# Attention phase: Q and K stacks regrouped by head dimension, with mask and maximum rows interleaved and the contraction cut to the rows in use

A Trainium2 kernel in raw Bass, reviewed for correctness before it was run.

## The reference

~~~python
import numpy as np
import jax
import jax.numpy as jnp
def _softmax(x, axis=-1):
    return jax.nn.softmax(x, axis=axis)
def _gelu(x):
    return jax.nn.gelu(x, approximate=True)
def _silu(x):
    return jax.nn.silu(x)
def _sigmoid(x):
    return jax.nn.sigmoid(x)
def _layernorm(x, axis=-1, eps=1e-05):
    m = jnp.mean(x, axis=axis, keepdims=True)
    v = jnp.var(x, axis=axis, keepdims=True)
    return (x - m) / jnp.sqrt(v + eps)
def _scatter_add(tgt, idx, src, axis=0):
    return tgt.at[idx].add(src)
def _segment_sum(src, seg, n):
    return jax.ops.segment_sum(src, seg, n)
kernel_name = 'mk_flamingo_gated_d2_seqx_r4_17af46'
def setup_inputs(seed: int=0):
    np.random.seed(seed)
    _w = jnp.asarray
    def _rec_inputs():
        import jax
        import jax.numpy as jnp
        _rk = jax.random.key(seed)
        x = -0.0002928 + 1 * jax.random.normal(jax.random.fold_in(_rk, 1), (8, 256, 512), jnp.float32)
        _lenS = 256 - jax.random.randint(jax.random.fold_in(_rk, 7), (8,), 0, max(1, 256 // 4) + 1, jnp.int32)
        _lenS2 = 256 - jax.random.randint(jax.random.fold_in(_rk, 8), (8,), 0, max(1, 256 // 4) + 1, jnp.int32)
        _ctx_2048P = jax.random.normal(jax.random.fold_in(_rk, 11), (8, 16, 512), jnp.float32)
        _ctx_2048c = jax.random.dirichlet(jax.random.fold_in(_rk, 511), 0.3 * jnp.ones((16,), jnp.float32), (8, 256))
        _ctx_2048t = jnp.einsum('bsk,bkd->bsd', _ctx_2048c, _ctx_2048P)
        _ctx_2048t = _ctx_2048t * jax.lax.rsqrt(jnp.mean(jnp.square(_ctx_2048t)) + 1e-12) * 0.953939
        ctx_2048 = -1.39393e-06 + 0.999914 * (_ctx_2048t + 0.3 * jax.random.normal(jax.random.fold_in(_rk, 611), (8, 256, 512), jnp.float32))
        fside_S2_0 = -0.00337071 + 1.01897 * jax.random.normal(jax.random.fold_in(_rk, 13), (256,), jnp.float32)
        _validS = jnp.arange(256)[None, :] < _lenS[:, None]
        _validS2 = jnp.arange(256)[None, :] < _lenS2[:, None]
        _causal = jnp.tril(jnp.ones((256, 256), dtype=bool))
        mask_Bx1x2048_fk1 = jnp.where(jnp.ones((8, 1, 512), dtype=bool), 1.0, 0.0).astype(jnp.float32)
        _g = jax.random.normal(jax.random.fold_in(_rk, 9001), (2, 2), jnp.float32)
        _g = jnp.sign(_g) * jnp.maximum(jnp.abs(_g), 1.0) + (_g == 0) * 1.0
        g_xattn = _g[0]
        g_ffn = _g[1]
        return (x, ctx_2048, fside_S2_0, mask_Bx1x2048_fk1, g_xattn, g_ffn)
    x, ctx_2048, fside_S2_0, mask_Bx1x2048_fk1, g_xattn, g_ffn = _rec_inputs()
    def _L0_xattn_setup():
        import math
        import jax, jax.numpy as jnp
        import numpy as np
        SIZE = 256
        HEADS = 16
        HEAD_DIM = SIZE // HEADS
        B, T, S = (2, 512, 512)
        NEG = 1000000.0
        key = jax.random.key(seed)
        ks = jax.random.split(key, 10)
        target = jax.random.normal(ks[0], (B, SIZE, T), dtype=jnp.float32)
        source = jax.random.normal(ks[1], (B, SIZE, S), dtype=jnp.float32)
        target_mask = (jax.random.uniform(ks[2], (B, 1, T)) > 0.1).astype(jnp.float32)
        source_mask = (jax.random.uniform(ks[3], (B, 1, S)) > 0.1).astype(jnp.float32)
        scale = 1.0 / math.sqrt(SIZE)
        Wq = jax.random.normal(ks[4], (SIZE, SIZE), dtype=jnp.float32) * scale
        Wk = jax.random.normal(ks[5], (SIZE, SIZE), dtype=jnp.float32) * scale
        Wv = jax.random.normal(ks[6], (SIZE, SIZE), dtype=jnp.float32) * scale
        bq = jax.random.normal(ks[7], (SIZE,), dtype=jnp.float32) * 0.01
        bk = jax.random.normal(ks[8], (SIZE,), dtype=jnp.float32) * 0.01
        bv = jax.random.normal(ks[9], (SIZE,), dtype=jnp.float32) * 0.01
        return {'target': target, 'source': source, 'target_mask': target_mask, 'source_mask': source_mask, 'Wq': Wq, 'bq': bq, 'Wk': Wk, 'bk': bk, 'Wv': Wv, 'bv': bv}
    _L0_xattn_all = _L0_xattn_setup()
    _L0_xattn_in = {k: v for k, v in _L0_xattn_all.items() if k in ('Wq', 'bq', 'Wk', 'bk', 'Wv', 'bv')}
    del _L0_xattn_all
    def _L0_ffn_setup():
        import jax, jax.numpy as jnp
        import numpy as np
        EPS = 1e-05
        def _quant_weight(w):
            scale = jnp.mean(jnp.abs(w)) + EPS
            wq = jnp.clip(jnp.round(w / scale), -1.0, 1.0) * scale
            return w + jax.lax.stop_gradient(wq - w)
        def _quant_act(x):
            scale = jnp.maximum(jnp.max(jnp.abs(x), axis=-1, keepdims=True), EPS) / 127.0
            xq = jnp.clip(jnp.round(x / scale), -128.0, 127.0) * scale
            return x + jax.lax.stop_gradient(xq - x)
        def bitlinear(x, w):
            return jnp.einsum('bsi,oi->bso', _quant_act(x), _quant_weight(w))
        key = jax.random.key(seed)
        k1, k2, k3, k4 = jax.random.split(key, 4)
        d_model, d_ff = (512, 2048)
        B, S = (4, 512)
        x = jax.random.normal(k1, (B, S, d_model), dtype=jnp.float32)
        w_gate = jax.random.normal(k2, (d_ff, d_model), dtype=jnp.float32) * 0.02
        w_up = jax.random.normal(k3, (d_ff, d_model), dtype=jnp.float32) * 0.02
        w_down = jax.random.normal(k4, (d_model, d_ff), dtype=jnp.float32) * 0.02
        return {'x': x, 'w_gate': w_gate, 'w_up': w_up, 'w_down': w_down}
    _L0_ffn_all = _L0_ffn_setup()
    _L0_ffn_in = {k: v for k, v in _L0_ffn_all.items() if k in ('w_gate', 'w_up', 'w_down')}
    del _L0_ffn_all
    def _L1_xattn_setup():
        import jax, jax.numpy as jnp
        import numpy as np
        key = jax.random.key(seed)
        ks = jax.random.split(key, 5)
        B, D, L, NH = (2, 256, 512, 8)
        H = D // NH
        return {'v': jax.random.normal(ks[0], (B, D, L), jnp.float32), 'k': jax.random.normal(ks[1], (H, L), jnp.float32) * 0.1, 'bias': jax.random.normal(ks[2], (D,), jnp.float32), 'x1': jax.random.normal(ks[3], (B, D, L), jnp.float32), 'x2': jax.random.normal(ks[4], (B, D, L), jnp.float32), 'num_heads': NH}
    _L1_xattn_all = _L1_xattn_setup()
    _L1_xattn_in = {k: v for k, v in _L1_xattn_all.items() if k in ('k',)}
    del _L1_xattn_all
    def _L1_ffn_setup():
        import jax, jax.numpy as jnp
        import numpy as np
        FP8_MAX = 448.0
        def _fp8_matmul(x2d, w):
            scale_x = jnp.maximum(jnp.max(jnp.abs(x2d)) / FP8_MAX, 1e-06)
            scale_w = jnp.maximum(jnp.max(jnp.abs(w)) / FP8_MAX, 1e-06)
            x8 = (x2d / scale_x).astype(jnp.float8_e4m3fn)
            w8 = (w / scale_w).astype(jnp.float8_e4m3fn)
            out = jnp.matmul(x8.astype(x2d.dtype), w8.astype(x2d.dtype).T)
            return out * (scale_x * scale_w)
        key = jax.random.key(seed)
        k1, k2, k3 = jax.random.split(key, 3)
        dim = 512
        B, S = (4, 512)
        x = jax.random.normal(k1, (B, S, dim), dtype=jnp.float32)
        std = 0.5 * dim ** (-0.5)
        w_fc = jax.random.normal(k2, (4 * dim, dim), dtype=jnp.float32) * std
        w_proj = jax.random.normal(k3, (dim, 4 * dim), dtype=jnp.float32) * std
        return {'x': x, 'w_fc': w_fc, 'w_proj': w_proj}
    _L1_ffn_all = _L1_ffn_setup()
    _L1_ffn_in = {k: v for k, v in _L1_ffn_all.items() if k in ('w_fc', 'w_proj')}
    del _L1_ffn_all
    return {'x': x, 'ctx_2048': ctx_2048, 'fside_S2_0': fside_S2_0, 'mask_Bx1x2048_fk1': mask_Bx1x2048_fk1, 'g_xattn': g_xattn, 'g_ffn': g_ffn, 'L0_xattn_Wq': _L0_xattn_in['Wq'], 'L0_xattn_bq': _L0_xattn_in['bq'], 'L0_xattn_Wk': _L0_xattn_in['Wk'], 'L0_xattn_bk': _L0_xattn_in['bk'], 'L0_xattn_Wv': _L0_xattn_in['Wv'], 'L0_xattn_bv': _L0_xattn_in['bv'], 'L0_ffn_w_gate': _L0_ffn_in['w_gate'], 'L0_ffn_w_up': _L0_ffn_in['w_up'], 'L0_ffn_w_down': _L0_ffn_in['w_down'], 'L1_xattn_k': _L1_xattn_in['k'], 'L1_ffn_w_fc': _L1_ffn_in['w_fc'], 'L1_ffn_w_proj': _L1_ffn_in['w_proj']}
def reference(x, ctx_2048, fside_S2_0, mask_Bx1x2048_fk1, g_xattn, g_ffn, L0_xattn_Wq, L0_xattn_bq, L0_xattn_Wk, L0_xattn_bk, L0_xattn_Wv, L0_xattn_bv, L0_ffn_w_gate, L0_ffn_w_up, L0_ffn_w_down, L1_xattn_k, L1_ffn_w_fc, L1_ffn_w_proj):
    import jax
    import jax.numpy as jnp
    def _L0_xattn_ref(target, source, target_mask, source_mask, Wq, bq, Wk, bk, Wv, bv):
        import math
        import jax, jax.numpy as jnp
        import numpy as np
        SIZE = 256
        HEADS = 16
        HEAD_DIM = SIZE // HEADS
        B, T, S = (2, 512, 512)
        NEG = 1000000.0
        b, _, t = target.shape
        s = source.shape[-1]
        q = jnp.einsum('oc,bct->bot', Wq, target) + bq[None, :, None]
        k = jnp.einsum('oc,bcs->bos', Wk, source) + bk[None, :, None]
        v = jnp.einsum('oc,bcs->bos', Wv, source) + bv[None, :, None]
        q = q.reshape(b, HEADS, HEAD_DIM, t)
        k = k.reshape(b, HEADS, HEAD_DIM, s)
        v = v.reshape(b, HEADS, HEAD_DIM, s)
        dot = jnp.einsum('bhdt,bhds->bhts', q, k) / math.sqrt(HEAD_DIM)
        mask = target_mask[:, :, :, None] * source_mask[:, :, None, :]
        dot = mask * dot - (1.0 - mask) * NEG
        amap = jax.nn.softmax(dot, axis=-1) * mask
        out = jnp.einsum('bhts,bhds->bhdt', amap, v)
        return out.reshape(b, HEADS * HEAD_DIM, t)
    def _L0_ffn_ref(x, w_gate, w_up, w_down):
        import jax, jax.numpy as jnp
        import numpy as np
        EPS = 1e-05
        def _quant_weight(w):
            scale = jnp.mean(jnp.abs(w)) + EPS
            wq = jnp.clip(jnp.round(w / scale), -1.0, 1.0) * scale
            return w + jax.lax.stop_gradient(wq - w)
        def _quant_act(x):
            scale = jnp.maximum(jnp.max(jnp.abs(x), axis=-1, keepdims=True), EPS) / 127.0
            xq = jnp.clip(jnp.round(x / scale), -128.0, 127.0) * scale
            return x + jax.lax.stop_gradient(xq - x)
        def bitlinear(x, w):
            return jnp.einsum('bsi,oi->bso', _quant_act(x), _quant_weight(w))
        gate = jax.nn.sigmoid(bitlinear(x, w_gate))
        up = bitlinear(x, w_up)
        h = gate * up
        return bitlinear(h, w_down)
    def _L1_xattn_ref(v, k, bias, x1, x2, num_heads):
        import jax, jax.numpy as jnp
        import numpy as np
        B, D, L = v.shape
        H = D // num_heads
        fft_size = 2 * L
        vr = v.reshape(B, H, num_heads, L)
        x1r = x1.reshape(B, H, num_heads, L)
        x2r = x2.reshape(B, H, num_heads, L)
        kv = vr[:, :, :, None, :] * x2r[:, :, None, :, :]
        k_f = jnp.fft.rfft(k.astype(jnp.float32), n=fft_size)
        y = jnp.fft.irfft(jnp.fft.rfft(kv, n=fft_size) * k_f[None, :, None, None, :], n=fft_size)[..., :L]
        skip = bias.astype(jnp.float32).reshape(H, num_heads)[None, :, :, None, None]
        y = y + kv * skip
        out = jnp.einsum('bhijl,bhil->bhjl', y, x1r)
        return out.reshape(B, D, L)
    def _L1_ffn_ref(x, w_fc, w_proj):
        import jax, jax.numpy as jnp
        import numpy as np
        FP8_MAX = 448.0
        def _fp8_matmul(x2d, w):
            scale_x = jnp.maximum(jnp.max(jnp.abs(x2d)) / FP8_MAX, 1e-06)
            scale_w = jnp.maximum(jnp.max(jnp.abs(w)) / FP8_MAX, 1e-06)
            x8 = (x2d / scale_x).astype(jnp.float8_e4m3fn)
            w8 = (w / scale_w).astype(jnp.float8_e4m3fn)
            out = jnp.matmul(x8.astype(x2d.dtype), w8.astype(x2d.dtype).T)
            return out * (scale_x * scale_w)
        shape = x.shape
        x2d = x.reshape(-1, shape[-1])
        h = _fp8_matmul(x2d, w_fc)
        h = jnp.square(jax.nn.relu(h))
        out = _fp8_matmul(h, w_proj)
        return out.reshape(*shape[:-1], -1)
    x = x + jnp.tanh(g_xattn[0]) * _L0_xattn_ref(_layernorm(x, axis=-1), ctx_2048, mask_Bx1x2048_fk1, mask_Bx1x2048_fk1, L0_xattn_Wq, L0_xattn_bq, L0_xattn_Wk, L0_xattn_bk, L0_xattn_Wv, L0_xattn_bv)
    x = x + jnp.tanh(g_ffn[0]) * _L0_ffn_ref(_layernorm(x, axis=-1), L0_ffn_w_gate, L0_ffn_w_up, L0_ffn_w_down)
    x = x + jnp.tanh(g_xattn[1]) * _L1_xattn_ref(_layernorm(x, axis=-1), L1_xattn_k, fside_S2_0, ctx_2048, ctx_2048, 8)
    x = x + jnp.tanh(g_ffn[1]) * _L1_ffn_ref(_layernorm(x, axis=-1), L1_ffn_w_fc, L1_ffn_w_proj)
    return x
_drawn_inputs = setup_inputs
def setup_inputs(seed=0):
    import zlib
    import numpy as np
    out = dict(_drawn_inputs(seed))
    spreads = {'g_ffn': (-1.0, 0.6)}
    factors = {'L0_xattn_bq': 64.0, 'L0_xattn_bk': 64.0, 'L0_xattn_bv': 39.736, 'L0_ffn_w_gate': 5.656}
    for name, (base, spread) in spreads.items():
        noise = np.random.default_rng([zlib.crc32(name.encode()), seed]).standard_normal(out[name].shape)
        drawn = base * np.exp(spread * noise) if base else spread * noise
        out[name] = jnp.asarray(drawn.astype(out[name].dtype))
    for name, factor in factors.items():
        out[name] = (out[name] * factor).astype(out[name].dtype)
    return out
~~~

## The kernel before

This version passed the check below.

Parts that the change does not touch are left out, as marked.

~~~python
from contextlib import ExitStack
import concourse.bass as bass
from concourse import mybir
F32 = mybir.dt.float32
BF16 = mybir.dt.bfloat16
ALU = mybir.AluOpType
ACT = mybir.ActivationFunctionType
AX = mybir.AxisListType
P = 128
B = 8
C = 256
L = 512
CT = C // P
LT = L // P
ROWT = B * CT
HEADS, HD = 16, 16
UH = 8
NEG = 1.0e6
FF = 2048
MAGIC = 1.5 * 2.0 ** 23
QEPS = 1e-5
LN_EPS = 1e-5
Q_PART = (0, 0, 1, 1, 0, 2)
K_PART = (0, 1, 0, 1, 2, 0)
BLOCKS = len(Q_PART)
MASK_ROW = BLOCKS * HD
MAX_ROW = MASK_ROW + BLOCKS
EXTRA = BLOCKS + 2
def batch_loads(b, par):
    return 16 * (b - par) + 32
def slot_loads(b, par):
    return (2 * BLOCKS + 2) * (8 * (b - par) + 16)
class Core:
    pass
def row_stats(core, t):
    core.nc.vector.bn_stats(core.bn[:, bass.ds(t, 1), :], core.X[:, bass.ds(t, 1), :]).then_inc(core.stats_step, 1)
LN_STEPS = ROWT + 7
def ln_vector(core, dve, r):
# ... lines 39 to 58 left out
def phase_project(core, ctx, A):
    nc, X = core.nc, core.X
    RING = 3
    with ExitStack() as free:
        def sb(name, shape, dt):
            return free.enter_context(nc.sbuf_tensor(name, shape, dt))
        def sem(name):
            return ctx.enter_context(nc.semaphore(name))
# ... lines 67 to 88 left out
        ps = free.enter_context(nc.psum_tensor("ps_a", [P, 8, L], F32))
# ... lines 90 to 106 left out
        QS, KS = 0, 1
        def nth(b, s):
            return 2 * b + (1 if s == KS else 2)
        with nc.Block() as block:
            @block.sync
            def _(sp):
# ... lines 113 to 118 left out
                def load_mask(b):
                    if b >= 2:
                        sp.wait_ge(f_ready, nth(b - 2, QS))
                    sp.dma_start(mb[:, b % 2, 0, :], A["mask"][b].to_broadcast([P, L])).then_inc(mb_loaded[b % 2], 16)
                def load_weights(b):
                    if b >= 2:
# ... lines 125 to 137 left out
                sp.dma_start(m8[:, 0, :], A["mask"].rearrange("b a l -> (b a) l")).then_inc(m_loaded, 16)
                for i, n in ((1, "wkT"), (2, "wvT")):
                    sp.dma_start(w[:, i], A[n].rearrange("(k p) o -> p k o", p=P)).then_inc(w_loaded, 16)
                for i in range(4):
                    sp.dma_start(core.X[:, 4 * i:4 * i + 4], A["x"][2 * i:2 * i + 2]
                                 .rearrange("b (ct p) l -> p (b ct) l", p=P)).then_inc(core.x_loaded[i], 16)
                    if i == 0:
                        load_ctx(0)
                        sp.dma_start(bias[:, 0, :], A["bq"]).then_inc(s_loaded, 16)
                        sp.dma_start(bias[:, 1, :], A["bk"]).then_inc(s_loaded, 16)
                        sp.dma_start(bv[:], A["bv"].unsqueeze(0).to_broadcast([P, C])).then_inc(s_loaded, 16)
                        sp.dma_start(ms[:], A["mask_cols"]).then_inc(s_loaded, 16)
                        sp.dma_start(core.gates[:, 0:2], A["g_xattn"].unsqueeze(0).to_broadcast([P, 2]))\
                            .then_inc(g_loaded, 16)
                        sp.dma_start(core.gates[:, 2:4], A["g_ffn"].unsqueeze(0).to_broadcast([P, 2]))\
                            .then_inc(g_loaded, 16)
                        sp.dma_start(core.ident[:], A["ident"]).then_inc(c_loaded, 16)
                sp.dma_start(w[:, 0], A["wqT"].rearrange("(k p) o -> p k o", p=P)).then_inc(q_loaded, 16)
                load_mask(0)
                load_ctx(1)
# ... lines 158 to 161 left out
                for b in range(B):
                    store_parts(b, KS)
                    if b + RING < B:
                        load_ctx(b + RING)
                    store_parts(b, QS)
                    if b + 2 < B:
                        load_mask(b + 2)
                        load_weights(b + 2)
                    store_values(b)
                    if b == 1:
                        sp.wait_ge(rows_ready, 2)
                        sp.dma_start(core.mask_q, rows8[:, 0]).then_inc(rows_stored, 16)
                        sp.dma_start(core.mask_k, rows8[:, 1]).then_inc(rows_stored, 16)
                sp.wait_ge(rows_stored, 32)
                for p in range(2):
                    sp.wait_ge(qk_stored[p], 96 * (B // 2))
                    sp.wait_ge(v_stored[p], 16 * (B // 2))
            @block.gpsimd
            def _(pool):
                n = [0]
                def step(ins):
                    ins.then_inc(split_step, 1)
                    n[0] += 1
                    pool.wait_ge(split_step, n[0])
                nc.gpsimd.memset(vp[:, :, :, :, HD:HD + 1], 1.0).then_inc(consts_set, 1)
                pool.wait_ge(m_loaded, 16)
                step(nc.gpsimd.tensor_scalar(m8[:, 1, :], m8[:, 0, :], -1.0, NEG, ALU.add, ALU.mult))
                for side in range(2):
                    src = m8[:, side, :]
                    step(nc.gpsimd.tensor_copy(part8[:, side, 0, :], src))
                    step(nc.gpsimd.tensor_tensor(r8[:, 2 * side, :], src, part8[:, side, 0, :], ALU.subtract))
                    step(nc.gpsimd.tensor_copy(part8[:, side, 1, :], r8[:, 2 * side, :]))
                    step(nc.gpsimd.tensor_tensor(part8[:, side, 2, :], r8[:, 2 * side, :], part8[:, side, 1, :],
                                                 ALU.subtract))
                    for j, part_j in enumerate((Q_PART, K_PART)[side]):
                        step(nc.gpsimd.tensor_copy(rows8[:, side, j, :], part8[:, side, part_j, :]))
                    nc.gpsimd.memset(rows8[:, side, BLOCKS:EXTRA, :], float(side)).then_inc(rows_ready, 1)
                def rest1(b, s):
                    pool.wait_ge(p1_ready, nth(b, s))
# ... lines 201 to 245 left out
            def _(pe):
# ... lines 247 to 255 left out
                def queries(b):
                    pe.wait_ge(xn_ready, CT * (b + 1))
                    if b == 0:
                        pe.wait_ge(q_loaded, 16)
# ... lines 260 to 282 left out
                pe.wait_ge(wrun_ready, B + 2)
                nc.tensor.matmul(ps[:, 0, 0:3], ones[:], wrun[:], start=True, stop=True).then_inc(wtot_ready, 1)
            @block.vector
            def _(dve):
# ... lines 287 to 358 left out
def phase_attention(core, ctx, A):
    nc, X = core.nc, core.X
    DW = UH * L // P
    with ExitStack() as free:
        def sb(name, shape, dt):
            return free.enter_context(nc.sbuf_tensor(name, shape, dt))
        def sem(name):
            return ctx.enter_context(nc.semaphore(name))
        Q = sb("q_stack", [P, 4, UH, L], BF16)
        K = sb("k_stack", [P, 4, UH, L], BF16)
        V = sb("v_all", [P, 2, LT, HEADS, HD + 1], F32)
        mb = sb("mb_b", [P, 2, L], F32)
        pr = sb("probs", [P, 2, 4, L], F32)
        mneg = sb("mneg", [P, 2, LT, UH], F32)
        mm16 = sb("mm16", [P, 2, LT, 2 * UH], BF16)
        mrow = sb("mrow", [2 * UH, L], BF16)
        odd = sb("odd_heads", [P, 2, L], F32)
        den = sb("den", [P, 2, DW], F32)
        inv = sb("inv", [P, 2, DW], F32)
        inv_all = sb("inv_all", [P, 2, L], F32)
        num = sb("num", [P, 2, L], F32)
        S = free.enter_context(nc.psum_tensor("ps_s", [P, 4, L], F32))
        M = free.enter_context(nc.psum_tensor("ps_m", [P, 3, L], F32))
        O = free.enter_context(nc.psum_tensor("ps_o", [P, L], F32))
        RT = M[:, 2, :].bitcast(BF16)
        wc = sb("w_sweep2", [P, 2, 3, L], F32)
        wc_loaded = [sem(f"wc2_loaded{n}") for n in range(2)]
        w_rounded, w_clipped, w_ternary = sem("w_rounded"), sem("w_clipped"), sem("w_ternary")
        gate_ready, o_cleared = sem("gated_mask"), sem("o_cleared")
        zeroed = [sem(f"zeroed{i}") for i in range(4)]
        qk_loaded = [sem(f"qk_loaded{i}") for i in range(4)]
        v_loaded = [sem(f"v_loaded{i}") for i in range(2)]
        m_placed = [sem(f"m_placed{i}") for i in range(2)]
        max_mm, max_red = sem("max_mm"), sem("max_red")
        m_parts, m_split, m_turned, mrow_ready = sem("m_parts"), sem("m_split"), sem("m_turned"), sem("mrow_ready")
        scores_done, exp_done, pv_step, u_ready = (sem(n) for n in ("scores_done", "exp_done", "pv_step", "u_ready"))
        den_out, den_placed, num_placed, inv_out, all_placed = ([sem(n + str(i)) for i in range(2)] for n in (
            "den_out", "den_placed", "num_placed", "inv_out", "all_placed"))
        inv_ready, w_ready, att_ready, x_updated = (sem(n) for n in ("inv_ready", "w_ready", "att_ready", "x_updated"))
        STEPS = 2 * LT
        TILES = UH * LT
        EACH = TILES // STEPS
        HALF = TILES // 2
        STATS_STEP, DEN_STEP, TURN_STEP = 2, 4, 4
        TURN_SLOT = EACH * (TURN_STEP + 1)
        LOADS = 16 * (2 * BLOCKS + 2)
        def tiles(k, more, more2):
            js = range(EACH * k, EACH * (k + 1))
            return [(1, HALF + j, j) if j < HALF else (2, j - HALF, j) for j in js if (more, more2)[j // HALF]]
        def bank(j):
            return (j if j < TURN_SLOT else j + 1) % 3
        def over_batches(eng, batch):
            batch(0, 0, True, False)
            with eng.Fori(0, (B - 2) // 2) as i:
                batch(2 * i + 1, 1, False, False)
                batch(2 * i + 2, 0, False, False)
            batch(B - 1, 1, False, True)
        with nc.Block() as block:
            @block.sync
            def _(sp):
                def load_unit(b, slot, h, fresh=False):
                    for blk in range(BLOCKS):
                        for dst, src, part in ((Q, core.q_parts, Q_PART[blk]), (K, core.k_parts, K_PART[blk])):
                            s = src[bass.ds(b, 1), part, h * P:(h + 1) * P, :]
                            sp.dma_start(dst[blk * HD:(blk + 1) * HD, slot],
                                         s.rearrange("a (h d) l -> d (a h) l", d=HD)).then_inc(qk_loaded[slot], 16)
                    if fresh:
                        sp.wait_ge(zeroed[slot], 2)
                    for dst, src in ((Q, core.mask_q), (K, core.mask_k)):
                        s = src[bass.ds(b, 1)].rearrange("a r l -> r a l").to_broadcast([EXTRA, UH, L])
                        sp.dma_start(dst[MASK_ROW:MASK_ROW + EXTRA, slot], s).then_inc(qk_loaded[slot], 16)
                def load_batch(b, par):
                    sp.dma_start(V[:, par].rearrange("p a h d -> p (a h d)"),
                                 core.v_rows[bass.ds(b, 1)].rearrange("a p n -> p (a n)")).then_inc(v_loaded[par], 16)
                    sp.dma_start(mb[:, par, :], A["mask"][bass.ds(b, 1), 0, :].to_broadcast([P, L]))\
                        .then_inc(v_loaded[par], 16)
                def load_weights(u, h):
                    sp.dma_start(wc[:, h], A["w3"][bass.ds(u, 1)].rearrange("a p m l -> p (a m) l"))\
                        .then_inc(wc_loaded[h], 16)
                def place_max(v, slot, h):
                    sp.wait_ge(mrow_ready, v + 1)
                    sp.dma_start(Q[MAX_ROW:MAX_ROW + 2, slot], mrow[:]).then_inc(m_placed[h], 16)
                load_unit(0, 0, 0, fresh=True)
                load_unit(0, 1, 1, fresh=True)
                load_batch(0, 0)
                load_weights(0, 0)
                load_weights(1, 1)
                sp.wait_ge(zeroed[2], 2)
                sp.wait_ge(zeroed[3], 2)
                place_max(0, 0, 0)
                def gather_den(u, h, b):
                    sp.wait_ge(u_ready, 2 * u + 2)
                    rows = core.den_rows[h].rearrange("(g two) l -> two g l", two=2)
                    sp.dma_start(rows[0], num[HD:P:32, h, :]).then_inc(den_out[h], 16)
                    sp.dma_start(rows[1], odd[HD:P:32, h, :]).then_inc(den_out[h], 16)
                    sp.wait_ge(den_out[h], 32 * (b + 1))
                    sp.dma_start(den[:, h, :], core.den_rows[h].rearrange("q (s n) -> (q s) n", n=DW))\
                        .then_inc(den_placed[h], 16)
                    for g in range(4):
                        sp.dma_start(num[32 * g + HD:32 * g + 32, h, :], odd[32 * g:32 * g + HD, h, :])\
                            .then_inc(num_placed[h], 16)
                def store_inv(u, h):
# ... lines 461 to 463 left out
                def spread_inv(h, b):
                    sp.wait_ge(inv_out[h], 16 * (b + 1))
                    sp.dma_start(inv_all[:, h, :], core.inv_rows[h].unsqueeze(1).to_broadcast([UH, HD, L]))\
                        .then_inc(all_placed[h], 16)
                def batch(b, par, first, last):
                    for h in range(2):
                        u = 2 * b + h
                        if not last:
                            if not first:
                                sp.wait_ge(scores_done, 2 * STEPS * (u - 1))
                            load_unit(b + 1, 2 * (1 - par) + h, h)
                        if not (first and h == 0):
                            gather_den(u - 1, 1 - h, b + h - 1)
# ... lines 477 to 490 left out
                            sp.wait_ge(w_ternary, 3 * u)
                            load_weights(u + 1, 1 - h)
                    if last:
                        gather_den(u, h, b)
                        store_inv(u, h)
                        spread_inv(h, b)
                over_batches(sp, batch)
            @block.gpsimd
            def _(pool):
                for slot in (1, 3):
                    nc.gpsimd.memset(Q[96:P, slot], 0.0).then_inc(zeroed[slot], 1)
                    nc.gpsimd.memset(K[96:P, slot], 0.0).then_inc(zeroed[slot], 1)
                pool.wait_ge(zeroed[1], 2)
                pool.wait_ge(zeroed[3], 2)
                def batch(b, par, first, last):
                    for h in range(2):
                        u = 2 * b + h
                        if not (first and h == 0):
                            normalise(u - 1, 1 - h, 1 - par if h == 0 else par, b + h - 1)
                        if h == 0:
                            pool.wait_ge(v_loaded[par], batch_loads(b, par))
                            nc.gpsimd.tensor_tensor(mb[:, par, :], mb[:, par, :],
                                                    core.tanh_g[:, 0:1].to_broadcast([P, L]), ALU.mult)\
                                .then_inc(gate_ready, 1)
                            pool.wait_ge(gate_ready, b + 1)
# ... lines 516 to 541 left out
            def _(act):
                def rows_of_max(v, h, before):
                    act.wait_ge(m_turned, v + 1)
                    if not same(v, 0):
                        act.wait_ge(m_placed[1 - h], 16 * before)
                    nc.scalar.activation(mrow[:], RT[0:2 * UH, 0:L], ACT.Copy).then_inc(mrow_ready, 1)
                rows_of_max(0, 0, 0)
                def evacuate(u, h, G, bu):
# ... lines 550 to 556 left out
                def batch(b, par, first, last):
                    for h in range(2):
                        u = 2 * b + h
                        for k in range(STEPS):
                            n = STEPS * u + k
                            for slot in range(2):
                                act.wait_ge(scores_done, 2 * n + slot + 1)
                                if not (first and h == 0 and k < 2):
                                    act.wait_ge(pv_step, n - 1)
                                nc.scalar.activation(pr[:, k % 2, 2 * slot:2 * slot + 2, :],
                                                     S[:, 2 * slot:2 * slot + 2, :], ACT.Exp).then_inc(exp_done, 1)
                                if slot == 0 and k == 0 and not (first and h == 0):
                                    evacuate(u - 1, 1 - h, 1, b + h - 1)
                                if slot == 0 and k == LT:
                                    evacuate(u, h, 0, b)
                                if slot == 0 and k == TURN_STEP + 1 and not (last and h == 1):
                                    rows_of_max(u + 1, 1 - h, b + 1)
                            if 1 <= k <= 3:
# ... lines 575 to 581 left out
                over_batches(act, batch)
            @block.tensor
            def _(pe):
                def max_tile(v, slot, tile, j):
                    hd, tc = tile // LT, tile % LT
                    n = TILES * v + tile
                    if j == TURN_SLOT + 2:
                        pe.wait_ge(mrow_ready, v)
                    elif TURN_SLOT <= j < TURN_SLOT + 2:
                        pe.wait_ge(max_red, n - 1)
                    elif not (same(v, 0) and tile < 3):
                        pe.wait_ge(max_red, n - 2)
                    nc.tensor.matmul(M[:, bank(j), :], Q[:, slot, hd, tc * P:(tc + 1) * P], K[:, slot, hd, :],
                                     start=True, stop=True).then_inc(max_mm, 1)
                def turn_max(v, h, more):
                    pe.wait_ge(m_split, v + 1)
                    if more:
                        pe.wait_ge(max_red, TILES * v + HALF + TURN_SLOT - 2)
                    for tc in range(LT):
                        mm = nc.tensor.transpose(RT[0:2 * UH, tc * P:(tc + 1) * P], mm16[:, h, tc, :],
                                                 core.ident16[:])
                    mm.then_inc(m_turned, 1)
                def scores(u, slot4, k, pair, first):
                    n = STEPS * u + k
                    if k == 0 and not first:
                        pe.wait_ge(exp_done, 2 * n)
                    elif k > 0:
                        pe.wait_ge(exp_done, 2 * n + pair - 1)
                    for g in (2 * pair, 2 * pair + 1):
                        hd = 2 * g + k // LT
                        mm = nc.tensor.matmul(S[:, g, :], K[:, slot4, hd, (k % LT) * P:(k % LT + 1) * P],
                                              Q[:, slot4, hd, :], start=True, stop=True)
                    mm.then_inc(scores_done, 1)
                def pv(u, par, h, k):
                    G, sc = k // LT, k % LT
                    pe.wait_ge(exp_done, 2 * (STEPS * u + k) + 2)
                    if sc == 0:
                        pe.wait_ge(u_ready, 2 * u + G)
                    for g in range(4):
                        mm = nc.tensor.matmul(O[32 * g:32 * g + HD + 1, :], V[:, par, sc, h * UH + 2 * g + G, :],
                                              pr[:, k % 2, g, :], start=(sc == 0), stop=(sc == LT - 1))
                    mm.then_inc(pv_step, 1)
                pe.wait_ge(qk_loaded[0], LOADS)
                for tile in range(HALF):
                    max_tile(0, 0, tile, HALF + tile)
                for tile in range(HALF, TILES):
                    max_tile(0, 0, tile, tile - HALF)
                pe.wait_ge(qk_loaded[1], LOADS)
                for tile in range(HALF):
                    max_tile(1, 1, tile, HALF + tile)
                    if HALF + tile == TURN_SLOT - 1:
                        pe.wait_ge(o_cleared, 1)
                        turn_max(0, 0, True)
                def batch(b, par, first, last):
                    for h in range(2):
                        u = 2 * b + h
                        start = first and h == 0
                        more = not (last and h == 1)
                        slot4 = 2 * par + h
                        pe.wait_ge(m_placed[h], 16 * (b + 1))
                        for k in range(STEPS):
                            ts = tiles(k, more, not last)
                            def maxima(some):
                                for ahead, tile, j in some:
                                    if j == HALF:
                                        pe.wait_ge(qk_loaded[(slot4 + 2) % 4], slot_loads(b + 1, 1 - par))
                                    max_tile(u + ahead, (slot4 + ahead) % 4, tile, j)
                            scores(u, slot4, k, 0, start)
# ... lines 650 to 666 left out
            def _(dve):
                def reduce_tile(v, h, tile, j):
                    dve.wait_ge(max_mm, TILES * v + tile + 1)
                    nc.vector.tensor_reduce(mneg[:, h, tile % LT, tile // LT:tile // LT + 1], M[:, bank(j), :],
                                            AX.X, ALU.max, negate=True).then_inc(max_red, 1)
                def split_max(v, h, first):
                    dve.wait_ge(max_red, TILES * (v + 1))
                    if not first:
                        dve.wait_ge(m_turned, v - 1)
                    nc.vector.tensor_copy(mm16[:, h, :, 0:UH], mneg[:, h]).then_inc(m_parts, 1)
                    dve.wait_ge(m_parts, v + 1)
                    nc.vector.tensor_tensor(mm16[:, h, :, UH:2 * UH], mneg[:, h], mm16[:, h, :, 0:UH], ALU.subtract)\
                        .then_inc(m_split, 1)
                def invert(u, h, b):
                    dve.wait_ge(den_placed[h], 16 * (b + 1))
                    nc.vector.reciprocal(inv[:, h, :], den[:, h, :]).then_inc(inv_ready, 1)
                def statistics(u):
                    dve.wait_ge(x_updated, u + 1)
                    dve.wait_ge(core.x_loaded[0], 16)
                    row_stats(core, u)
                for slot in (0, 2):
                    nc.vector.memset(Q[96:P, slot], 0.0).then_inc(zeroed[slot], 1)
                    nc.vector.memset(K[96:P, slot], 0.0).then_inc(zeroed[slot], 1)
                nc.vector.memset(O[:], 0.0).then_inc(o_cleared, 1)
                for tile in range(HALF):
                    reduce_tile(0, 0, tile, HALF + tile)
                for tile in range(HALF, TILES):
                    reduce_tile(0, 0, tile, tile - HALF)
                split_max(0, 0, True)
                for tile in range(HALF):
                    reduce_tile(1, 1, tile, HALF + tile)
                def batch(b, par, first, last):
# ... lines 699 to 716 left out
KT = FF // P
NCH = FF // L
FP8_MAX = 448.0
GROUP = 8
NGRP = C // GROUP
# ... lines 722 to 733 left out
def phase_bitlinear(core, ctx, A):
    nc, X = core.nc, core.X
    with ExitStack() as free:
        def sb(name, shape, dt):
            return free.enter_context(nc.sbuf_tensor(name, shape, dt))
        def sem(name):
            return ctx.enter_context(nc.semaphore(name))
# ... lines 741 to 749 left out
        G = free.enter_context(nc.psum_tensor("ps_g", [P, 2, 2, L], F32))
        XTP = free.enter_context(nc.psum_tensor("ps_xt", [P, 2 * L], BF16))
        HTP = free.enter_context(nc.psum_tensor("ps_ht", [P, 2, 2 * L], BF16))
        D = free.enter_context(nc.psum_tensor("ps_d", [P, L], F32))
# ... lines 754 to 767 left out
        with nc.Block() as block:
# ... lines 769 to 876 left out
            def _(dve):
# ... lines 878 to 912 left out
                def chunk_max(t, par, c):
                    dve.wait_ge(h_ready, NCH * t + c + 1)
                    nc.vector.tensor_reduce(col(par, H0 + c), h[:, par, c * L:(c + 1) * L], AX.X, ALU.max,
                                            apply_absolute_value=True).then_inc(hmax_ready, 1)
                def statistics(t):
                    dve.wait_ge(xf_updated, t + 1)
# ... lines 919 to 962 left out
            def _(pool):
                def tile(t, par, first, last):
                    pool.wait_ge(d_taken, t + 1)
                    pool.wait_ge(xf_start, 1)
                    xt = X[:, bass.ds(t, 1), :]
                    nc.gpsimd.tensor_tensor(xt, xt, ds[:], ALU.add).then_inc(xf_updated, 1)
                over_tiles(pool, ROWT, tile)
def phase_longconv(core, ctx, A):
    nc, X, cT = core.nc, core.X, core.cT
    with ExitStack() as free:
        def sb(name, shape, dt):
            return free.enter_context(nc.sbuf_tensor(name, shape, dt))
        def sem(name):
            return ctx.enter_context(nc.semaphore(name))
        HALF = ROWT // 2
        NB = LT * B
# ... lines 979 to 981 left out
        T = sb("toeplitz_sb", [P, 2, L], F32)
# ... lines 983 to 990 left out
        Y = free.enter_context(nc.psum_tensor("ps_y", [P, 3, 2, L], F32))
        TP = free.enter_context(nc.psum_tensor("ps_turn", [P, 2, L], F32))
# ... lines 993 to 1002 left out
        def tile_of(i):
            return CT * (i % HALF) + i // HALF
        def columns(x, i):
            b, ct = i % HALF, i // HALF
            return x[:, :, b, ct * P:(ct + 1) * P]
# ... lines 1008 to 1014 left out
        with nc.Block() as block:
            @block.sync
            def _(sp):
                sp.dma_start(biasr[:], A["fside"].unsqueeze(0).to_broadcast([P, C])).then_inc(bias_loaded, 16)
                for g in range(NGRP):
                    par = g % 2
# ... lines 1021 to 1197 left out
SCALE_MIN = 1e-6
RING = 4
H_RING = 8
def phase_fp8_layer(core, ctx, A, out):
    nc, X = core.nc, core.X
    NRC = ROWT // 4
    XP = ROWT // 2
    HT = NRC * KT
    NP = HT // 2
    PER = KT // 2
    NZ = HT - 2
    FR = 3
    with ExitStack() as free:
        def sb(name, shape, dt):
            return free.enter_context(nc.sbuf_tensor(name, shape, dt))
        def sem(name):
            return ctx.enter_context(nc.semaphore(name))
# ... lines 1215 to 1229 left out
        PS = free.enter_context(nc.psum_tensor("ps_fp8", [P, 8, L], F32))
        TP = PS[:, 6:8, :].bitcast(BF16)
        D = PS[:, 4:8, :]
# ... lines 1233 to 1240 left out
        X_SCALES, Y_SCALES, OUT_SCALE = 4, 7, 11
# ... lines 1242 to 1258 left out
        with nc.Block() as block:
            @block.scalar
            def _(act):
# ... lines 1262 to 1266 left out
                def split_x(p):
# ... lines 1268 to 1272 left out
                    nc.scalar.activation(xv(p), src, ACT.Copy, scale=col(RX))
                    nc.scalar.activation(xa(p), src, ACT.Abs, scale=col(RX20)).then_inc(split, 1)
                def place_x8(p):
                    act.wait_ge(x8_turned, p + 1)
# ... lines 1277 to 1298 left out
                def split_y(j):
# ... lines 1300 to 1305 left out
                    nc.scalar.activation(yv(j), src, ACT.Square, scale=col(KI))
                    nc.scalar.activation(y_anchor[:, j % 2], src, ACT.Square, scale=col(K10)).then_inc(split, 1)
                def take_out(c, r):
                    act.wait_ge(h8_used, PER * (c + 1))
# ... lines 1310 to 1319 left out
            def _(pool):
                pool.wait_ge(mx_ready, 1)
                nc.gpsimd.partition_all_reduce(col(MA), col(MX), P, bass.bass_isa.ReduceOp.max).then_inc(all_ready, 1)
                pool.wait_ge(mx_ready, 2)
                nc.gpsimd.partition_all_reduce(col(ZA), col(ZM), P, bass.bass_isa.ReduceOp.max).then_inc(all_ready, 1)
                for c in range(NRC - 1):
                    for r in range(4):
# ... lines 1327 to 1376 left out
            def _(dve):
# ... lines 1378 to 1385 left out
                for p in range(XP):
                    dve.wait_ge(xn_ready, 2 * p + 2)
                    nc.vector.tensor_reduce(mx[:, p:p + 1], xn[:, 2 * p:2 * p + 2, :], AX.XY, ALU.max,
                                            apply_absolute_value=True).then_inc(mx_part, 1)
                dve.wait_ge(mx_part, XP)
                nc.vector.tensor_reduce(col(MX), mx[:, 0:XP], AX.X, ALU.max).then_inc(mx_ready, 1)
# ... lines 1392 to 1396 left out
                for p in range(XP):
# ... lines 1398 to 1402 left out
                    nc.vector.scalar_tensor_tensor(x8[:, p % 2, :], flat(xa(p)), FLOOR8, flat(xv(p)), ALU.max,
                                                   ALU.subtract, reverse1=True).then_inc(x8_ready, 1)
                for q in range(NP - 1):
                    dve.wait_ge(relu_done, q + 1)
# ... lines 1407 to 1422 left out
                for j in range(NP):
# ... lines 1424 to 1429 left out
                    nc.vector.scalar_tensor_tensor(h8[:, j % 4, :], y_anchor[:, j % 2], FLOOR8, yv(j), ALU.max,
                                                   ALU.subtract, reverse1=True).then_inc(h8_ready, 1)
                dve.wait_ge(h8_used, NP)
                for r in range(4):
# ... lines 1434 to 1436 left out
            def _(sp):
                for c in range(NRC):
                    for r in range(4):
# ... lines 1440 to 1442 left out
                        else:
                            sp.wait_ge(x_last, r + 1)
                        sp.dma_start(out[t // CT, (t % CT) * P:(t % CT + 1) * P], X[:, t, :]).then_inc(out_stored, 16)
                sp.wait_ge(out_stored, 16 * ROWT)
def build(nc, A, out):
    core = Core()
    core.nc = nc
    core.q_parts = nc.dram_tensor("q_parts", (B, 3, C, L), BF16, kind="Internal").ap()
    core.k_parts = nc.dram_tensor("k_parts", (B, 3, C, L), BF16, kind="Internal").ap()
    core.v_rows = nc.dram_tensor("v_rows", (B, P, LT * HEADS * (HD + 1)), F32, kind="Internal").ap()
    core.den_rows = nc.dram_tensor("den_rows", (2, UH, L), F32, kind="Internal").ap()
    core.inv_rows = nc.dram_tensor("inv_rows", (2, UH, L), F32, kind="Internal").ap()
    core.mask_q = nc.dram_tensor("mask_q", (B, EXTRA, L), BF16, kind="Internal").ap()
    core.mask_k = nc.dram_tensor("mask_k", (B, EXTRA, L), BF16, kind="Internal").ap()
    with ExitStack() as ctx:
        def sb(name, shape, dt):
            return ctx.enter_context(nc.sbuf_tensor(name, shape, dt))
        core.X = sb("X", [P, ROWT, L], F32)
        core.mean = sb("mean", [P, ROWT], F32)
        core.rstd = sb("rstd", [P, ROWT], F32)
        core.gates = sb("gates", [P, 4], F32)
        core.tanh_g = sb("tanh_g", [P, 4], F32)
        core.ident = sb("ident_sb", [P, P], F32)
        core.ident16 = sb("ident16", [P, P], BF16)
        columns = sb("columns", [P, 16], F32)
        core.warm, core.magic, core.down_gain = columns[:, 0:1], columns[:, 1:2], columns[:, 2:3]
        core.w_scale, core.w_recip = columns[:, 3:6], columns[:, 6:9]
        core.w8_scale, core.w8_max = columns[:, 9:11], columns[:, 11:13]
        core.bn = sb("bn", [P, ROWT, 6], F32)
        core.ln_tmp = sb("ln_tmp", [P, 4, ROWT], F32)
        core.stats_step, core.var_ready, core.std_ready = (ctx.enter_context(nc.semaphore(n)) for n in (
# ... lines 1474 to 1478 left out
        with ExitStack() as conv:
            core.cT = conv.enter_context(nc.sbuf_tensor("ctxT_sb", [P, LT, B, C], F32))
            core.cT_loaded = ctx.enter_context(nc.semaphore("cT_loaded"))
# ... lines 1482 to 1484 left out
def kernel(**inputs):
    import numpy as np
    import concourse.bacc as bacc
    from concourse.bass_utils import run_bass_kernel_spmd
    def arr(name):
        return np.ascontiguousarray(inputs[name])
    def columns(v):
        return np.ascontiguousarray(v.reshape(CT, P).T)
    def chunks(*names):
        w = [inputs[n].T.reshape(-1, P, inputs[n].shape[0]).transpose(1, 0, 2).reshape(P, -1, L) for n in names]
        return np.ascontiguousarray(np.stack(w, axis=2).transpose(1, 0, 2, 3))
    eye = np.eye(P, dtype=np.float32)
    kpad = np.pad(inputs["L1_xattn_k"], ((0, 0), (P - 1, 0)))
    toeplitz = np.stack([kpad[:, P - 1 - m:P - 1 - m + L] for m in range(P)], axis=1)
    arrays = {
        "x": arr("x"), "ctx": arr("ctx_2048"), "mask": arr("mask_Bx1x2048_fk1"), "g_xattn": arr("g_xattn"),
        "g_ffn": arr("g_ffn"), "bq": columns(inputs["L0_xattn_bq"]), "bk": columns(inputs["L0_xattn_bk"]),
        "mask_cols": np.ascontiguousarray(inputs["mask_Bx1x2048_fk1"].reshape(B, LT, P).transpose(2, 0, 1)),
        "bv": arr("L0_xattn_bv"),
        "wqT": np.ascontiguousarray(inputs["L0_xattn_Wq"].T), "wkT": np.ascontiguousarray(inputs["L0_xattn_Wk"].T),
        "wvT": np.ascontiguousarray(inputs["L0_xattn_Wv"].T),
        "w3": chunks("L0_ffn_w_gate", "L0_ffn_w_up", "L0_ffn_w_down"),
        "w8": np.ascontiguousarray(chunks("L1_ffn_w_fc", "L1_ffn_w_proj").transpose(0, 2, 1, 3).reshape(-1, P, L)),
        "ctxT": np.ascontiguousarray(inputs["ctx_2048"].transpose(2, 0, 1)),
        "fside": arr("fside_S2_0"), "toeplitz": toeplitz,
        "ident": eye,
    }
    nc = bacc.Bacc("TRN2", target_bir_lowering=False, num_devices=1)
    A = {n: nc.dram_tensor("in_" + n, a.shape, mybir.dt.from_np(a.dtype), kind="ExternalInput").ap()
         for n, a in arrays.items()}
    out = nc.dram_tensor("out", (B, C, L), F32, kind="ExternalOutput").ap()
# ... lines 1516 to 1519 left out
~~~

## The change

The stacked Q and K operands now keep, for each head dimension d, seven adjacent partitions: six bf16 part blocks and one extra row. Sixteen dimensions fill 112 partitions. The host permutes the output columns of Wq and Wk and their biases, so that the eight heads of one dimension lie together in DRAM and every load of a part block moves long contiguous runs. The extra rows are padded to sixteen in DRAM, so the loads fill every row the matmuls read. The zeroing memsets of the old tail rows and their semaphores can therefore go, and the matmuls contract over `0:ROWS`.

~~~diff
--- before.py
+++ after.py
@@ -22,11 +22,12 @@
 LN_EPS = 1e-5
 Q_PART = (0, 0, 1, 1, 0, 2)
 K_PART = (0, 1, 0, 1, 2, 0)
 BLOCKS = len(Q_PART)
-MASK_ROW = BLOCKS * HD
-MAX_ROW = MASK_ROW + BLOCKS
+STEP = BLOCKS + 1
+ROWS = STEP * HD
 EXTRA = BLOCKS + 2
+MAX_ROW = STEP * BLOCKS + BLOCKS
 def batch_loads(b, par):
     return 16 * (b - par) + 32
 def slot_loads(b, par):
     return (2 * BLOCKS + 2) * (8 * (b - par) + 16)
@@ -169,11 +170,13 @@
                         load_weights(b + 2)
                     store_values(b)
                     if b == 1:
                         sp.wait_ge(rows_ready, 2)
-                        sp.dma_start(core.mask_q, rows8[:, 0]).then_inc(rows_stored, 16)
-                        sp.dma_start(core.mask_k, rows8[:, 1]).then_inc(rows_stored, 16)
-                sp.wait_ge(rows_stored, 32)
+                        for side, dst in ((0, core.mask_q), (1, core.mask_k)):
+                            sp.dma_start(dst[:, 0:EXTRA], rows8[:, side]).then_inc(rows_stored, 16)
+                            for e in range(EXTRA, HD, 2):
+                                sp.dma_start(dst[:, e:e + 2], rows8[:, side, BLOCKS:EXTRA]).then_inc(rows_stored, 16)
+                sp.wait_ge(rows_stored, 2 * 16 * (1 + (HD - EXTRA) // 2))
                 for p in range(2):
                     sp.wait_ge(qk_stored[p], 96 * (B // 2))
                     sp.wait_ge(v_stored[p], 16 * (B // 2))
             @block.gpsimd
@@ -384,9 +387,8 @@
         wc = sb("w_sweep2", [P, 2, 3, L], F32)
         wc_loaded = [sem(f"wc2_loaded{n}") for n in range(2)]
         w_rounded, w_clipped, w_ternary = sem("w_rounded"), sem("w_clipped"), sem("w_ternary")
         gate_ready, o_cleared = sem("gated_mask"), sem("o_cleared")
-        zeroed = [sem(f"zeroed{i}") for i in range(4)]
         qk_loaded = [sem(f"qk_loaded{i}") for i in range(4)]
         v_loaded = [sem(f"v_loaded{i}") for i in range(2)]
         m_placed = [sem(f"m_placed{i}") for i in range(2)]
         max_mm, max_red = sem("max_mm"), sem("max_red")
@@ -415,19 +417,17 @@
             batch(B - 1, 1, False, True)
         with nc.Block() as block:
             @block.sync
             def _(sp):
-                def load_unit(b, slot, h, fresh=False):
+                def load_unit(b, slot, h):
                     for blk in range(BLOCKS):
                         for dst, src, part in ((Q, core.q_parts, Q_PART[blk]), (K, core.k_parts, K_PART[blk])):
                             s = src[bass.ds(b, 1), part, h * P:(h + 1) * P, :]
-                            sp.dma_start(dst[blk * HD:(blk + 1) * HD, slot],
-                                         s.rearrange("a (h d) l -> d (a h) l", d=HD)).then_inc(qk_loaded[slot], 16)
-                    if fresh:
-                        sp.wait_ge(zeroed[slot], 2)
+                            sp.dma_start(dst[blk:ROWS:STEP, slot],
+                                         s.rearrange("a (d h) l -> d (a h) l", d=HD)).then_inc(qk_loaded[slot], 16)
                     for dst, src in ((Q, core.mask_q), (K, core.mask_k)):
-                        s = src[bass.ds(b, 1)].rearrange("a r l -> r a l").to_broadcast([EXTRA, UH, L])
-                        sp.dma_start(dst[MASK_ROW:MASK_ROW + EXTRA, slot], s).then_inc(qk_loaded[slot], 16)
+                        s = src[bass.ds(b, 1)].rearrange("a r l -> r a l").to_broadcast([HD, UH, L])
+                        sp.dma_start(dst[BLOCKS:ROWS:STEP, slot], s).then_inc(qk_loaded[slot], 16)
                 def load_batch(b, par):
                     sp.dma_start(V[:, par].rearrange("p a h d -> p (a h d)"),
                                  core.v_rows[bass.ds(b, 1)].rearrange("a p n -> p (a n)")).then_inc(v_loaded[par], 16)
                     sp.dma_start(mb[:, par, :], A["mask"][bass.ds(b, 1), 0, :].to_broadcast([P, L]))\
@@ -436,16 +436,14 @@
                     sp.dma_start(wc[:, h], A["w3"][bass.ds(u, 1)].rearrange("a p m l -> p (a m) l"))\
                         .then_inc(wc_loaded[h], 16)
                 def place_max(v, slot, h):
                     sp.wait_ge(mrow_ready, v + 1)
-                    sp.dma_start(Q[MAX_ROW:MAX_ROW + 2, slot], mrow[:]).then_inc(m_placed[h], 16)
-                load_unit(0, 0, 0, fresh=True)
-                load_unit(0, 1, 1, fresh=True)
+                    sp.dma_start(Q[MAX_ROW:MAX_ROW + STEP + 1:STEP, slot], mrow[:]).then_inc(m_placed[h], 16)
+                load_unit(0, 0, 0)
+                load_unit(0, 1, 1)
                 load_batch(0, 0)
                 load_weights(0, 0)
                 load_weights(1, 1)
-                sp.wait_ge(zeroed[2], 2)
-                sp.wait_ge(zeroed[3], 2)
                 place_max(0, 0, 0)
                 def gather_den(u, h, b):
                     sp.wait_ge(u_ready, 2 * u + 2)
                     rows = core.den_rows[h].rearrange("(g two) l -> two g l", two=2)
@@ -496,13 +494,8 @@
                         spread_inv(h, b)
                 over_batches(sp, batch)
             @block.gpsimd
             def _(pool):
-                for slot in (1, 3):
-                    nc.gpsimd.memset(Q[96:P, slot], 0.0).then_inc(zeroed[slot], 1)
-                    nc.gpsimd.memset(K[96:P, slot], 0.0).then_inc(zeroed[slot], 1)
-                pool.wait_ge(zeroed[1], 2)
-                pool.wait_ge(zeroed[3], 2)
                 def batch(b, par, first, last):
                     for h in range(2):
                         u = 2 * b + h
                         if not (first and h == 0):
@@ -590,9 +583,10 @@
                     elif TURN_SLOT <= j < TURN_SLOT + 2:
                         pe.wait_ge(max_red, n - 1)
                     elif not (same(v, 0) and tile < 3):
                         pe.wait_ge(max_red, n - 2)
-                    nc.tensor.matmul(M[:, bank(j), :], Q[:, slot, hd, tc * P:(tc + 1) * P], K[:, slot, hd, :],
+                    nc.tensor.matmul(M[:, bank(j), :], Q[0:ROWS, slot, hd, tc * P:(tc + 1) * P],
+                                     K[0:ROWS, slot, hd, :],
                                      start=True, stop=True).then_inc(max_mm, 1)
                 def turn_max(v, h, more):
                     pe.wait_ge(m_split, v + 1)
                     if more:
@@ -608,10 +602,10 @@
                     elif k > 0:
                         pe.wait_ge(exp_done, 2 * n + pair - 1)
                     for g in (2 * pair, 2 * pair + 1):
                         hd = 2 * g + k // LT
-                        mm = nc.tensor.matmul(S[:, g, :], K[:, slot4, hd, (k % LT) * P:(k % LT + 1) * P],
-                                              Q[:, slot4, hd, :], start=True, stop=True)
+                        mm = nc.tensor.matmul(S[:, g, :], K[0:ROWS, slot4, hd, (k % LT) * P:(k % LT + 1) * P],
+                                              Q[0:ROWS, slot4, hd, :], start=True, stop=True)
                     mm.then_inc(scores_done, 1)
                 def pv(u, par, h, k):
                     G, sc = k // LT, k % LT
                     pe.wait_ge(exp_done, 2 * (STEPS * u + k) + 2)
@@ -683,11 +677,8 @@
                 def statistics(u):
                     dve.wait_ge(x_updated, u + 1)
                     dve.wait_ge(core.x_loaded[0], 16)
                     row_stats(core, u)
-                for slot in (0, 2):
-                    nc.vector.memset(Q[96:P, slot], 0.0).then_inc(zeroed[slot], 1)
-                    nc.vector.memset(K[96:P, slot], 0.0).then_inc(zeroed[slot], 1)
                 nc.vector.memset(O[:], 0.0).then_inc(o_cleared, 1)
                 for tile in range(HALF):
                     reduce_tile(0, 0, tile, HALF + tile)
                 for tile in range(HALF, TILES):
@@ -1451,10 +1442,10 @@
     core.k_parts = nc.dram_tensor("k_parts", (B, 3, C, L), BF16, kind="Internal").ap()
     core.v_rows = nc.dram_tensor("v_rows", (B, P, LT * HEADS * (HD + 1)), F32, kind="Internal").ap()
     core.den_rows = nc.dram_tensor("den_rows", (2, UH, L), F32, kind="Internal").ap()
     core.inv_rows = nc.dram_tensor("inv_rows", (2, UH, L), F32, kind="Internal").ap()
-    core.mask_q = nc.dram_tensor("mask_q", (B, EXTRA, L), BF16, kind="Internal").ap()
-    core.mask_k = nc.dram_tensor("mask_k", (B, EXTRA, L), BF16, kind="Internal").ap()
+    core.mask_q = nc.dram_tensor("mask_q", (B, HD, L), BF16, kind="Internal").ap()
+    core.mask_k = nc.dram_tensor("mask_k", (B, HD, L), BF16, kind="Internal").ap()
     with ExitStack() as ctx:
         def sb(name, shape, dt):
             return ctx.enter_context(nc.sbuf_tensor(name, shape, dt))
         core.X = sb("X", [P, ROWT, L], F32)
@@ -1492,17 +1483,19 @@
         return np.ascontiguousarray(v.reshape(CT, P).T)
     def chunks(*names):
         w = [inputs[n].T.reshape(-1, P, inputs[n].shape[0]).transpose(1, 0, 2).reshape(P, -1, L) for n in names]
         return np.ascontiguousarray(np.stack(w, axis=2).transpose(1, 0, 2, 3))
+    def by_dim(v):
+        return np.ascontiguousarray(v.reshape(v.shape[:-1] + (CT, P // HD, HD)).swapaxes(-1, -2).reshape(v.shape))
     eye = np.eye(P, dtype=np.float32)
     kpad = np.pad(inputs["L1_xattn_k"], ((0, 0), (P - 1, 0)))
     toeplitz = np.stack([kpad[:, P - 1 - m:P - 1 - m + L] for m in range(P)], axis=1)
     arrays = {
         "x": arr("x"), "ctx": arr("ctx_2048"), "mask": arr("mask_Bx1x2048_fk1"), "g_xattn": arr("g_xattn"),
-        "g_ffn": arr("g_ffn"), "bq": columns(inputs["L0_xattn_bq"]), "bk": columns(inputs["L0_xattn_bk"]),
+        "g_ffn": arr("g_ffn"), "bq": columns(by_dim(inputs["L0_xattn_bq"])), "bk": columns(by_dim(inputs["L0_xattn_bk"])),
         "mask_cols": np.ascontiguousarray(inputs["mask_Bx1x2048_fk1"].reshape(B, LT, P).transpose(2, 0, 1)),
         "bv": arr("L0_xattn_bv"),
-        "wqT": np.ascontiguousarray(inputs["L0_xattn_Wq"].T), "wkT": np.ascontiguousarray(inputs["L0_xattn_Wk"].T),
+        "wqT": by_dim(inputs["L0_xattn_Wq"].T), "wkT": by_dim(inputs["L0_xattn_Wk"].T),
         "wvT": np.ascontiguousarray(inputs["L0_xattn_Wv"].T),
         "w3": chunks("L0_ffn_w_gate", "L0_ffn_w_up", "L0_ffn_w_down"),
         "w8": np.ascontiguousarray(chunks("L1_ffn_w_fc", "L1_ffn_w_proj").transpose(0, 2, 1, 3).reshape(-1, P, L)),
         "ctxT": np.ascontiguousarray(inputs["ctx_2048"].transpose(2, 0, 1)),
~~~

## The check

The check is the build for the chip, then a run in the instruction-level simulator with its race detector on. The run must end, and the outputs must be finite and agree with the reference within bounds. The ways it can end:

A. it passes
B. a data race: two accesses to the same memory (SBUF, PSUM or DRAM) that nothing orders, a PSUM bank conflict among them
C. a semaphore race: a wait that different increments can meet, or an increment or clear that is not ordered with a wait and can change what the wait sees
D. deadlock or hang: instructions wait on each other for ever, whether the build finds the cycle, the simulator stops, or the run times out
E. NaN or inf turns up in an output or on the way
F. wrong values: finite, but they differ from the reference by more than the check allows
G. a read of memory that was never written or still holds another tile's data, or an access out of bounds
H. the build refuses the kernel: no space, an operand or instruction that the hardware rules do not allow, or a check of the builder such as low-precision accumulation
I. the chip stops the program with an error

## The review, before the run

**Row cover and uninitialised reads.** This is the first risk, because the memsets of `Q[96:P]` and `K[96:P]` are gone. With `STEP` = 7 and `ROWS` = 112, `dst[blk:ROWS:STEP, slot]` gives partitions blk, blk+7, …, blk+105, which is 16 rows for each blk in 0..5. `dst[BLOCKS:ROWS:STEP, slot]` gives 6, 13, …, 111, again 16. Together they are 96 + 16 = 112 distinct rows. Both matmul sites read only `0:ROWS`, so partitions 112 to 127 are never read.

**Extra rows in DRAM.** `mask_q` and `mask_k` grow to `HD` = 16 rows per batch. The first store fills rows 0..7. The loop `range(EXTRA, HD, 2)` fills 8, 10, 12 and 14, two rows each, from `rows8[:, side, BLOCKS:EXTRA]`, which holds 0.0 for Q and 1.0 for K. Padding rows therefore contribute 0 × 1. No row stays unwritten.

**Count of `rows_stored`.** Two sides times (1 + 4) stores times 16 is 160. The wait is `2 * 16 * (1 + (HD - EXTRA) // 2)`, also 160. It stands before the end of the block, so `rows8` is not released early and the attention loads see finished DRAM.

**Maximum rows.** Extra e sits at partition 7e + 6. `MAX_ROW` = 48 is e = 6, and the slice 48:56:7 yields 48 and 55, so e = 6 and 7. The K rows there are 1.0. The Q rows there are zero during the maxima pass, because every `load_unit` rewrites them. `mrow` is [16, 512] into [2, 8, 512], the same pairing as before.

**Permutation.** `by_dim` sends channel ct·128 + h·16 + d to ct·128 + d·8 + h. The load reads `"a (d h) l -> d (a h) l"` with d = 16 inside `h*P:(h+1)*P`, which is exactly that order. Weights and both biases are permuted alike, on the output axis. `wvT` and `bv` stay head-major, and `pv` still indexes V by head. Q and K share one row order, so the dot product is unchanged apart from summation order.

**Ordering on the stacks.** `qk_loaded[slot]` still gets 14 loads of 16, matching `LOADS` and `slot_loads`. Reuse of a slot still waits `sp.wait_ge(scores_done, 2 * STEPS * (u - 1))`. `place_max` follows `mrow_ready`, which follows the maxima matmuls, which follow the loads. PE waits on `m_placed` before the scores. The removed `zeroed` waits only ordered later work against memsets that no longer exist, and removing waits creates no cycle.

**Legality.** The strided partitions appear only in DMAs and only in dim 0. The Trainium skill, page "SBUF — State Buffer", demands a one-row partition step only of compute engines, and the matmul operands start at 0 with step one. `num[HD:P:32, h, :]` already used this slicing form, with a length not divisible by the step. A contraction of 112 rows is within 128.

**Least trusted place.** The loads of a slot are in flight together and write interleaved partitions, for example 0, 7, … and 1, 8, …. Their bytes are disjoint, but a detector working on bounding ranges would report them. The earlier version already had two unordered stores to interleaved DRAM rows, `rows[0]` and `rows[1]` of `den_rows`, and passed, which argues for exact footprints. The padded mask stores are the same DRAM case. The SBUF write form has no precedent in the shown code.

**Numerics.** The negated maximum now enters the sum in the middle, not at the end. Accumulation is fp32 and intermediate sizes stay of the order of the maximum, so the change is rounding. The mask input is all ones, so the K mask rows are 0 and no 1e6 term meets the scores.

**Names.** `MASK_ROW` and `zeroed` have no remaining use in the visible lines. A use in the lines left out would stop the build, but neither has a likely purpose there.

Chances: A 88%, B 4%, C 1%, D 1%, E 1%, F 2%, G 1%, H 2%, I 0%.

Forecast: A.

## The result

The version passed the check. It also gave the right result on a Trainium2 chip.

## Why

The riskiest part was dropping the memsets of `Q[96:P]` and `K[96:P]`. They had zeroed partitions 104 to 127, which no load filled and the old full-height matmuls read. The new version reads fewer rows and fills every row it reads.

`dst[blk:ROWS:STEP, slot]` takes blk, blk+7, up to blk+105, which is 16 rows for each of six blocks. `dst[BLOCKS:ROWS:STEP, slot]` takes 6, 13, up to 111. That is 96 + 16 = 112 different rows. Both matmul sites shown that read the Q and K stacks slice `0:ROWS`. With one site left at 128 rows, partitions 112 to 127 would be read although nothing shown writes them (not run).

The extra rows needed a full source. `mask_q` and `mask_k` now have `HD` rows per batch. `dst[:, 0:EXTRA]` writes rows 0 to 7, and `range(EXTRA, HD, 2)` adds the pairs from 8, 10, 12 and 14. The source `rows8[:, side, BLOCKS:EXTRA]` holds `float(side)`, so each padding row contributes 0 times 1. `place_max` writes only the SBUF stack, so it leaves the zeros in `mask_q` as they are. Without the loop, the loads would read DRAM rows that nothing shown writes (not run).

The stores are counted: two sides times five stores times 16 is 160. The wait is `2 * 16 * (1 + (HD - EXTRA) // 2)`, which is also 160. Keeping the old 32 would have left a wait that different increments of the ten stores can meet (not run).

The maximum rows moved with the layout. `MAX_ROW` is 7 * 6 + 6 = 48, and `MAX_ROW:MAX_ROW + STEP + 1:STEP` gives 48 and 55, the extra rows 6 and 7. K holds 1.0 there. Q holds 0.0 there while the maxima are taken, because each `load_unit` restores it. Ending the slice at `MAX_ROW + STEP` would have named one row for a source that fills two (not run).

The order around these writes is unchanged. Fourteen loads of 16 make `LOADS` = 224, and PE waits for them before the maxima. `mrow_ready` follows those maxima through the reductions, `m_split` and `m_turned`. `place_max` waits for it, and the scores wait for `m_placed[h]`. A slot is refilled only after `sp.wait_ge(scores_done, 2 * STEPS * (u - 1))`, that is, once all units up to u - 2 have been scored, and unit u - 2 was the slot's last user. The removed `zeroed` waits ordered later work only against memsets that are gone.

The values depend on one permutation used consistently. `by_dim` turns (CT, 8 heads, 16 dims) into (CT, 16 dims, 8 heads) on the output axis. The load undoes it with `"a (d h) l -> d (a h) l"`. The two weights and both biases go through it, while `wvT` and `bv` do not, and `pv` still selects V by head. Leaving out `bq` would have added the wrong bias to most query channels and given finite wrong scores (not run); the inputs scale this bias by 64. A wrong `bk` is different: with a mask of all ones it adds the same amount to every score of one query, which the softmax cancels apart from rounding, so this check would probably not expose it (not run).

The runs do not separate these points. They show that the whole is right for these inputs, whose mask is all ones, so the mask rows of K are zero and a fault in their content could be hidden. The declarations of `rows8` and the part stores are in lines left out.

## On a chip

A simulator pass alone leaves open whether the DMA hardware addresses a partition step of seven in the same way, and whether the order holds under real timing. The Trainium skill, page "DMA: Bandwidth & Descriptors", says that the partition comes from dim 0, which is where this step stands. The chip run reported above gave the right result; only that run supports it, and other inputs and timings are not run.

## The review in hindsight

The forecast was right. The deciding step was the row count: "Together they are 96 + 16 = 112 distinct rows. Both matmul sites read only `0:ROWS`, so partitions 112 to 127 are never read." That closed the danger opened by removing the memsets, and the count of 160 for `rows_stored` and the rows 48 and 55 closed the next two.

The least trusted place, interleaved writes from loads in flight together, came out clean: no race was reported for the SBUF loads or for the padded DRAM stores. The argument from `den_rows` was indirect but pointed the right way.

One step was thinner than the rest. "intermediate sizes stay of the order of the maximum, so the change is rounding" was stated without a bound on the partial sums; the pass supports the conclusion, not the size.

## What to carry to other kernels

When a change removes a memset, list the rows each reader touches and the rows each load writes, and check that the second set covers the first. When a layout is permuted on the host, follow every tensor on that axis, biases included, to the access pattern that undoes it, and confirm which tensors must stay in the old order. Recompute each semaphore total when the number of DMAs behind it changes.
